# A change to a kernel

A Trainium2 kernel in raw Bass. Each change is traced through the code before it is run; then its result is given, and at the end why.

## The inputs

From the reference program:

~~~python
kernel_name = 'mk_xattn_ffn_d1_seqx_r8_2c07eb'
~~~

The reference program's inputs, by name, type and shape:

~~~text
x: float32 [16, 56, 256]
ctx_512: float32 [16, 1500, 64]
L0_xattn_Wq: float32 [256, 256]
L0_xattn_Wkv_expand: float32 [512, 64]
L0_xattn_Wout: float32 [256, 256]
L0_ffn_w_gate: float32 [1024, 256]
L0_ffn_w_up: float32 [1024, 256]
L0_ffn_w_down: float32 [256, 1024]
~~~

## The kernel

This version passes the check below. Parts that the changes do not touch are left out, as marked.

~~~python
from contextlib import ExitStack
from concourse import mybir
F32, BF16, F16 = mybir.dt.float32, mybir.dt.bfloat16, mybir.dt.float16
ALU = mybir.AluOpType
ACT = mybir.ActivationFunctionType
AX_X = mybir.AxisListType.X
P = 128
EPS = 1e-5
NEG = -3.0e38
MAGIC = 1.5 * 2.0 ** 23
CODED = MAGIC + 0x4600
NT_SLOT0 = 8
GU0 = NT_SLOT0
HT0 = GU0 + 2
DN0 = HT0 + 1
OP_SLOTS = [3, 4, 5, 6, 7, 8, 9]
AMAX_SLOTS = [4, 5, 6, 7, 8, 10, 11]
XQ_SLOTS = [5, 6, 7, 8, 10, 12, 13]
LN1_SLOTS = {-1: [1, 2], 0: [3], 1: [4], 2: [5], 3: [6]}
ABS_SLOTS = {(1, 'vector'): [0], (2, 'scalar'): [1], (3, 'scalar'): [2]}
MEAN_SLOTS = [2, 3, 4]
ROUND_SLOTS = [3, 3, 4, 4, 5, 5]
SIGN_SLOTS = [4, 4, 5, 5, 6, 6]
WARM_PRODUCTS = 9
WARM_MORE = {('wkvT', 1): 3, ('ctxT', 0): 1}
X_PARTS = [(0, 1), (1, 3), (3, 7)]
SYNC_LOADS = ['x0', 'ctx0', 'ctx1', 'x1', 'x2', 'f0', 'wo0', 'f1', 'f2']
ACT_LOADS = ['wkv0', 'ctx2', 'ctx3', 'wq0', 'tables']
K_FIRST, K_REST, K_ALL = (0, 1), (1, 4), (0, 4)
MISC_JOBS = {-1: [('wkvT', 0), ('wkvT', 1), ('ctxT', 0), ('wqT', 0), ('k', 0, K_FIRST, (0, 1)), ('xT', 0), ('q', 0, 1), ('ctxT', 1)],
             0: [('xT', 1), ('k', 0, K_REST, (0,)), ('k', 1, K_ALL, (0,)), ('k', 0, K_REST, (1,)), ('k', 1, K_ALL, (1,)),
                 ('q', 1, 2), ('v', 0), ('v', 2)],
             1: [('xT', 2), ('xT', 3), ('q', 2, 4)],
             2: [('v', 1), ('v', 3)],
             3: [('woT', 0), ('xT', 4), ('xT', 5), ('q', 4, 6)],
             4: [('xT', 6)],
             5: [('q', 6, 8)]}
VECTOR_READS = [('wkvT', 1), ('ctxT', 0), ('k', 0, K_FIRST, (0, 1)), ('k', 0, K_REST, (1,)), ('k', 1, K_ALL, (1,))]
SUB_BEHIND = {0: 2, 1: 2}
WIDE = [('k', 0, K_FIRST, (0, 1)), ('k', 0, K_REST, (0,)), ('k', 0, K_REST, (1,))]
KEY_GROUPS = [[], [(0, 2), (2, 4)]]
WIDENINGS = {2: [(1, 0, 0), (1, 1, 0)],
             3: [(1, 0, 1), (1, 1, 1)]}
ROUNDER = [('gpsimd', 'gpsimd'), ('gpsimd', 'gpsimd'), ('gpsimd', 'gpsimd'), ('gpsimd', 'gpsimd'), ('gpsimd', 'gpsimd'),
           ('gpsimd', 'gpsimd'), ('vector', 'gpsimd')]
FINISHER = ['gpsimd', 'gpsimd', 'gpsimd', 'gpsimd', 'gpsimd', 'vector', 'vector']
def xattn_ffn(nc, x, ctx_512, wq, wkv, wout, w_gate, w_up, w_down, out):
    B, S, C = x.shape
    L = ctx_512.shape[2]
    I = w_gate.shape[0]
    HD = 16
    R = 3
    NB = 4
    NH = C // HD
    T = B * S
    NT = T // P
    HALVES = C // P
    NP = B // 2
    PJ = NP // 2
    Q = 64
    RH = Q // HD
    HV = HD + 1
    CT = 2 * 2 * S
    KT = PJ * 2 * S
    VB = 4
    NC8 = I // P
    GC = 512
    NG = I // GC
    HC = GC // P
    WN = I * C
    WF = WN // P
    PIECE = 1024
    NPIECE = WF // PIECE
    SCALE = float(HD) ** -0.5
    assert T % P == 0 and S <= Q and HALVES == 2 and NG == 2 and KT <= 512 and NT == 7 and L == Q and NP == GU0
    SLOTS = DN0 + NT
    OP_AT = {s: t for t, s in enumerate(OP_SLOTS)}
    AMAX_AT = {s: t for t, s in enumerate(AMAX_SLOTS)}
    for slots in (OP_SLOTS, AMAX_SLOTS, MEAN_SLOTS, ROUND_SLOTS, SIGN_SLOTS):
        assert slots == sorted(slots)
    assert len(OP_AT) == len(AMAX_AT) == NT
    DV = 1
    assert [t for s in sorted(LN1_SLOTS) for t in LN1_SLOTS[s]] == list(range(DV, NT)) and max(LN1_SLOTS) <= OP_SLOTS[0]
    K_JOBS = [job for s in sorted(MISC_JOBS) for job in MISC_JOBS[s] if job[0] == "k"]
    Q_JOBS = [job for s in sorted(MISC_JOBS) for job in MISC_JOBS[s] if job[0] == "q"]
# ... lines 86 to 90 left out
    def ht_halves(t):
        return [("ht", t, 0), ("ht", t, 1)] if t == NT - 1 else [("ht", t, None)]
    misc_no = {job: n for n, job in enumerate(misc[-1])}
    for s in range(SLOTS):
# ... lines 95 to 103 left out
    def reader(job):
        return "vector" if job in VECTOR_READS else "scalar"
    with ExitStack() as ctx:
        def sb(name, shape, dt=F32):
            return ctx.enter_context(nc.sbuf_tensor(name, shape, dt))
        def sem(name):
            return ctx.enter_context(nc.semaphore(name))
        x_sb = sb("x_sb", [P, NT, C])
        ctx_sb = sb("ctx_sb", [2 * S, 2 * 2, 2 * L])
        wq_sb = sb("wq_sb", [P, HALVES, C])
        wkv_sb = sb("wkv_sb", [P, 4, L])
        wo_sb = sb("wo_sb", [P, HALVES, C])
        wf_sb = sb("wf_sb", [P, 3, WF])
# ... lines 117 to 119 left out
        woT = sb("woT", [P, HALVES, C])
        wkvT = sb("wkvT", [P, 2 * C])
        ctxT = sb("ctxT", [P, KT + Q - S])
        kT = sb("kT", [P, 2, HALVES, KT])
        k_wide = sb("k_wide", [P, 2, HALVES, RH, KT])
# ... lines 125 to 131 left out
        mx = sb("mx", [P, R, NH])
        ident = sb("ident", [P, P])
        ident_h = sb("ident_h", [P, P], F16)
        sel = sb("sel", [P, Q], BF16)
        causal = sb("causal", [P, S], BF16)
        head_mask = sb("head_mask", [P, 2 * RH])
        parity_mask = sb("parity_mask", [P, 2])
# ... lines 139 to 166 left out
        SC = ctx.enter_context(nc.psum_tensor("sc", [P, 4, 512], F32))
        MI = [ctx.enter_context(nc.psum_tensor(f"bank{i}", [P, 512], F32)) for i in range(NB)]
        x_in = [sem(f"x_in{i}") for i in range(len(X_PARTS))]
        ctx_in = sem("ctx_in")
        wkv_in, wq_in, wo_in = sem("wkv_in"), sem("wq_in"), sem("wo_in")
        wf_in = [sem(f"wf_in{i}") for i in range(3)]
        wt_in = [sem(f"wt_in{i}") for i in range(3)]
        out_done = sem("out_done")
        const_ready = sem("const_ready")
# ... lines 176 to 182 left out
        veps_first, rstd_first, xn_first = sem("veps_first"), sem("rstd_first"), sem("xn_first")
        kw_ready = [[sem(f"kw_ready{c}{g}") for g in range(len(KEY_GROUPS[c]))] for c in range(2)]
        misc_written = sem("misc_written")
        misc_read = [sem(f"misc_read{i}") for i in range(NB)]
        scores_written, sub_ready = sem("scores_written"), sem("sub_ready")
        rden_ready = sem("rden_ready")
        veps_ready, negm_ready, rstd_ready = sem("veps_ready"), sem("negm_ready"), sem("rstd_ready")
        y_ready = sem("y_ready")
        yint_ready = sem("yint_ready")
        asum_ready = [sem(f"asum_ready{w}") for w in range(3)]
        w_inv_ready = sem("w_inv_ready")
        w_int_ready, tern_ready = sem("w_int_ready"), sem("tern_ready")
        gu_written, silu_ready, h_ready = sem("gu_written"), sem("silu_ready"), sem("h_ready")
        gu_scale_ready = sem("gu_scale_ready")
        table_in_ready = sem("table_in_ready")
        warm_ready = sem("warm_ready")
        o_ready = sem("o_ready")
        r_ready = sem("r_ready")
        hint_ready = {(e, c): sem(f"hint_{e}{c}") for e in ("gpsimd", "vector") for c in range(NG)}
        def rounded(t, c):
            e = ROUNDER[t][c]
            return hint_ready[e, c], sum(ROUNDER[i][c] == e for i in range(t + 1))
        def wait_read(eng, *jobs):
            for bank in range(NB):
                counts = [misc_no[j] // NB + 1 for j in jobs if misc_no[j] % NB == bank]
                if counts:
                    eng.wait_ge(misc_read[bank], max(counts))
        def misc_read_at(job):
            return misc_read[misc_no[job] % NB], misc_no[job] // NB + 1
        def finished(t):
            if FINISHER[t] == "vector":
                return misc_read_at(("dn", t))
            return o_ready, FINISHER[:t + 1].count("gpsimd")
        CONSTS = ["ident", "minus_half", "head_mask", "sel", "causal", "ident_h"]
        def const(eng, name):
            eng.wait_ge(const_ready, CONSTS.index(name) + 1)
        def x_part(t):
            return next(i for i, (a, b) in enumerate(X_PARTS) if a <= t < b)
        def widen(eng, ops, c, hf, g):
            j0, j1 = KEY_GROUPS[c][g]
            cols = slice(2 * S * j0, 2 * S * j1)
            n = 2 * S * (j1 - j0)
            const(eng, "head_mask")
            wait_read(eng, *[job for job in K_JOBS if job[1] == c and job[2][0] <= j0 < job[2][1] and hf in job[3]])
            ops.tensor_tensor(k_wide[:, c, hf, :, cols], kT[:, c, hf, None, cols].to_broadcast([P, RH, n]),
                              head_mask[:, 0:RH, None].to_broadcast([P, RH, n]),
                              ALU.mult).then_inc(kw_ready[c][g], 1)
        x_v = x.rearrange("b s c -> (b s) c").rearrange("(t p) c -> p t c", p=P)
        out_v = out.rearrange("b s c -> (b s) c").rearrange("(t p) c -> p t c", p=P)
        def round_h(eng, ops, engine, t, c):
            if ROUNDER[t][c] != engine:
                return
            eng.wait_ge(r_ready, t + 1)
            if t >= 2:
                eng.wait_ge(misc_written, misc_no[("ht", t - 2, None)] + 1)
            ops.tensor_scalar(h_int[:, t % 2, c, :], h_sb[:, t % 3, GC * c:GC * c + GC], r_tok[:, 1, t:t + 1], CODED,
                              ALU.mult, ALU.add).then_inc(hint_ready[engine, c], 1)
        block = ctx.enter_context(nc.Block())
        def load(eng, name):
            kind, i = (name[:-1], int(name[-1])) if name[-1].isdigit() else (name, 0)
            if kind == "x":
                a, b = X_PARTS[i]
                eng.dma_start(x_sb[:, a:b, :], x_v[:, a:b, :]).then_inc(x_in[i], 16)
            elif kind == "ctx":
                eng.dma_start(ctx_sb[S // 2 * i:S // 2 * i + S // 2, :, :],
                              ctx_512[i::4, 0:S, :].rearrange("b (k e) l -> k b (e l)", e=2)).then_inc(ctx_in, 16)
            elif kind == "wkv":
                eng.dma_start(wkv_sb[:, :, :], wkv.rearrange("(p o) c -> p o c", o=4)).then_inc(wkv_in, 16)
            elif kind == "wq":
                eng.dma_start(wq_sb[:, :, :], wq.rearrange("(o p) c -> p o c", p=P)).then_inc(wq_in, 16)
            elif kind == "wo":
                eng.dma_start(wo_sb[:, :, :], wout.rearrange("(o p) c -> p o c", p=P)).then_inc(wo_in, 16)
            else:
                w = (w_gate, w_up, w_down)[i]
                eng.dma_start(wf_sb[:, i, :].rearrange("p (a c) -> p a c", c=w.shape[1]),
                              w.rearrange("(a p) c -> p a c", p=P)).then_inc(wf_in[i], 16)
        def read_misc(eng, copy, job):
            n = misc_no[job]
            kind, i = job[0], job[1]
            bank = MI[n % NB]
            eng.wait_ge(misc_written, n + 1)
            if kind == "wkvT":
                last = copy(wkvT[:, :].rearrange("l (p o) -> l o p", o=4)[:, 2 * i:2 * i + 2, :],
                            bank[:, 0:2 * P].rearrange("l (o p) -> l o p", o=2))
            elif kind == "ctxT":
                last = copy(ctxT[:, KT // 2 * i:KT // 2 * i + KT // 2].rearrange("l (k e) -> l e k", e=2),
                            bank[:, 0:KT // 2].rearrange("l (e k) -> l e k", e=2))
            elif kind == "k" and job in WIDE and reader(job) == "scalar":
                const(eng, "head_mask")
                (j0, j1), (hf,) = job[2:]
                for h in range(RH):
                    last = nc.scalar.activation(k_wide[:, i, hf, h, 2 * S * j0:2 * S * j1], bank[:, 0:2 * S * (j1 - j0)],
                                                ACT.Copy, scale=head_mask[:, h:h + 1])
            elif kind == "k" and job in WIDE:
                const(eng, "head_mask")
                (j0, j1), hfs = job[2:]
                width = 2 * S * (j1 - j0)
                for hf in job[3]:
                    last = nc.vector.tensor_tensor(k_wide[:, i, hf, :, 2 * S * j0:2 * S * j1],
                                                   bank[:, None, width * (hf - hfs[0]):width * (hf - hfs[0]) + width].to_broadcast([P, RH, width]),
                                                   head_mask[:, 0:RH, None].to_broadcast([P, RH, width]), ALU.mult)
            elif kind == "k":
                (j0, j1), hfs = job[2:]
                width = 2 * S * (j1 - j0)
                last = copy(kT[:, i, hfs[0]:hfs[-1] + 1, 2 * S * j0:2 * S * j1],
                            bank[:, 0:len(hfs) * width].rearrange("p (i k) -> p i k", i=len(hfs)))
            elif kind in ("wqT", "woT"):
                last = copy((wqT if kind == "wqT" else woT)[:, :, :],
                            bank[:, :].rearrange("p (i o) -> p i o", i=HALVES))
            elif kind == "xT":
                last = copy(xnT[:, :, P * i:P * i + P], bank[:, 0:C].rearrange("p (i o) -> p i o", i=HALVES))
            elif kind == "q":
                p0, p1 = job[1:]
                last = copy(qT[:, :, 2 * p0:2 * p1, 0:S],
                            bank[:, 0:2 * CT * (p1 - p0) // 2].rearrange("p (i b q) -> p i b q", i=HALVES, q=S), scale=SCALE)
            elif kind == "v":
                eng.wait_ge(pads_ready, 1)
                for par in range(2):
                    last = copy(v_wide[:, VB * i:VB * i + VB, :, HV * par:HV * par + HD],
                                bank[:, :].rearrange("p (b h d) -> p b h d", b=VB, d=HD),
                                scale=parity_mask[:, par:par + 1])
            elif kind == "mean":
                last = copy(w_scale[:, i:i + 1], bank[:, 0:1], bias=EPS)
            elif kind == "tr":
                if i >= 2:
                    eng.wait_ge(misc_written, misc_no[("pv", i - 2)] + 1)
                n0 = 4 * 2 * S * job[2]
                last = nc.scalar.activation(pT[:, i % 2, n0:n0 + 4 * 2 * S].rearrange("p (m b q) -> p m b q", m=4, b=2),
                                            bank[:, :].rearrange("p (m b q) -> p m b q", m=4, b=2)[:, :, :, 0:S], ACT.Exp)
            elif kind == "aT":
                last = copy(attnT[:, :, 2 * S * i:2 * S * i + 2 * S].rearrange("p i (b q) -> p i b q", b=2),
                            bank[:, 0:C].rearrange("p (i b q) -> p i b q", i=HALVES, b=2)[:, :, :, 0:S])
            elif kind == "xqT":
                codes = bank[:, :].bitcast(F16)[:, 0:C].rearrange("p (i o) -> p i o", i=HALVES)
                last = copy(xqT[:, i, :, :], codes, scale=256.0, bias=-1536.0)
            elif kind == "ht":
                if i >= 2:
                    eng.wait_ge(misc_written, misc_no[("dn", i - 2)] + 1)
                c0, c1 = (0, NC8) if job[2] is None else (HC * job[2], HC * job[2] + HC)
                codes = bank[:, :].bitcast(F16)[:, 0:P * (c1 - c0)]
                last = copy(hT[:, i % 2, c0:c1, :], codes.rearrange("p (c q) -> p c q", q=P), scale=256.0, bias=-1536.0)
            last.then_inc(misc_read[n % NB], 1)
        @block.sync
        def _(sp):
            for name in SYNC_LOADS:
                load(sp, name)
            for w in range(3):
                dst = wT[:, w, :, :, :].rearrange("p a k o -> p (a k) o") if w < 2 else \
                    wdT[:, :, :, :].rearrange("p k c o -> p (k c) o")
                sp.wait_ge(tern_ready, NPIECE * (w + 1))
                sp.dma_start_transpose(dst, tern[:, w, :]).then_inc(wt_in[w], 16)
            for t in range(NT):
                sp.wait_ge(*finished(t))
                sp.dma_start(out_v[:, t, :], o_sb[:, t, :]).then_inc(out_done, 16)
            sp.wait_ge(out_done, 16 * NT)
        @block.gpsimd
        def _(pool):
            def done(ins):
                ins.then_inc(const_ready, 1)
            def diagonal(ap, base, cols):
                return nc.gpsimd.affine_select(out=ap, in_=ap, compare_op=ALU.not_equal, fill=1.0, base=base,
                                               pattern=[[-1, cols]], channel_multiplier=1)
            own = sem("pool_chain")
            n = [0]
            def link(ins):
                n[0] += 1
                ins.then_inc(own, 1)
                pool.wait_ge(own, n[0])
            link(nc.gpsimd.memset(ident[:, :], 0.0))
            done(diagonal(ident[:, :], 0, P))
            done(nc.gpsimd.memset(minus_half[:, :], -0.5))
            link(nc.gpsimd.memset(head_mask[:, :], 1.0))
            link(nc.gpsimd.affine_select(out=head_mask[:, :], in_=head_mask[:, :], compare_op=ALU.is_ge, fill=0.0,
                                         base=0, pattern=[[-HD, 2 * RH]], channel_multiplier=1))
            link(nc.gpsimd.affine_select(out=head_mask[:, :], in_=head_mask[:, :], compare_op=ALU.is_ge, fill=0.0,
                                         base=HD - 1, pattern=[[HD, 2 * RH]], channel_multiplier=-1))
            done(nc.gpsimd.tensor_tensor(head_mask[:, 0:RH], head_mask[:, 0:RH], head_mask[:, RH:2 * RH], ALU.add))
            link(nc.gpsimd.memset(sel[:, :], 0.0))
            link(diagonal(sel[:, :], 0, Q))
            done(diagonal(sel[:, :], -Q, Q))
            link(nc.gpsimd.memset(causal[:, :], 0.0))
            link(nc.gpsimd.affine_select(out=causal[0:Q, :], in_=causal[0:Q, :], compare_op=ALU.is_ge, fill=NEG,
                                         base=0, pattern=[[-1, S]], channel_multiplier=1))
            done(nc.gpsimd.affine_select(out=causal[Q:, :], in_=causal[Q:, :], compare_op=ALU.is_ge, fill=NEG,
                                         base=0, pattern=[[-1, S]], channel_multiplier=1))
            const(pool, "causal")
            link(nc.gpsimd.memset(ident_h[:, :], 0.0))
            done(diagonal(ident_h[:, :], 0, P))
            def moments_to_factors(i):
                pool.wait_ge(mv_ready, i + 1)
                nc.gpsimd.tensor_scalar(veps[:, i:i + 1], mv[:, i:i + 1, 1], 1.0, EPS,
                                        ALU.mult, ALU.add).then_inc(veps_ready, 1)
                nc.gpsimd.tensor_scalar(negm[:, i:i + 1], mv[:, i:i + 1, 0], -1.0, 1.0,
                                        ALU.mult, ALU.mult).then_inc(negm_ready, 1)
            def power(i):
                pool.wait_ge(veps_ready, i + 1 - DV)
                nc.gpsimd.tensor_tensor(rstd[:, i:i + 1], veps[:, i:i + 1], minus_half[:, 0:1],
                                        ALU.pow).then_inc(rstd_ready, 1)
            def normalise(i, t, dst, ready):
                pool.wait_ge(negm_ready, i + 1 - DV)
                pool.wait_ge(rstd_ready, i + 1 - DV)
                nc.gpsimd.tensor_scalar(dst, x_sb[:, t, :], negm[:, i:i + 1], rstd[:, i:i + 1],
                                        ALU.add, ALU.mult).then_inc(ready, 1)
            def first_layer_norm(s):
                for t in LN1_SLOTS.get(s, []):
                    moments_to_factors(t)
                    power(t)
                    if t >= 4:
                        pool.wait_ge(misc_written, misc_no[("xT", t - 4)] + 1)
                    normalise(t, t, xn_sb[:, t % 4, :], xn_ready)
            for t in range(DV):
                pool.wait_ge(veps_first, t + 1)
                nc.gpsimd.tensor_tensor(rstd[:, t:t + 1], veps[:, t:t + 1], minus_half[:, 0:1],
                                        ALU.pow).then_inc(rstd_first, 1)
            first_layer_norm(-1)
            def widen_k(s):
                for c, hf, g in WIDENINGS.get(s, []):
                    widen(pool, nc.gpsimd, c, hf, g)
            def second_variance(s):
                if s in OP_AT:
                    moments_to_factors(NT + OP_AT[s])
            def second_rstd(s):
                if s in OP_AT:
                    power(NT + OP_AT[s])
            def second_layer_norm(s):
                if s in OP_AT:
                    t = OP_AT[s]
                    if t >= 2:
                        pool.wait_ge(y_amax_ready, t - 1)
                        pool.wait_ge(yint_ready, t - 1)
                    normalise(NT + t, t, y_sb[:, t % 2, :], yn_ready)
            def round_tokens(s):
                if s in AMAX_AT:
                    t = AMAX_AT[s]
                    pool.wait_ge(y_ready, t + 1)
                    if t >= 2:
                        pool.wait_ge(misc_written, misc_no[("xqT", t - 2)] + 1)
                    nc.gpsimd.tensor_scalar(y_int[:, t % 2, :], y_sb[:, t % 2, :], r_tok[:, 0, t:t + 1], CODED,
                                            ALU.mult, ALU.add).then_inc(yint_ready, 1)
            def round_weights(s):
                for i in range(3 * NPIECE):
                    if s == ROUND_SLOTS[i]:
                        w, c = divmod(i, NPIECE)
                        pool.wait_ge(w_inv_ready, w + 1)
                        piece = wf_sb[:, w, PIECE * c:PIECE * c + PIECE]
                        nc.gpsimd.tensor_scalar(piece, piece, w_inv[:, w:w + 1], MAGIC, ALU.mult,
                                                ALU.add).then_inc(w_int_ready, 1)
            def round_gated(s, c):
                t = s - GU0
                if 0 <= t < NT:
                    round_h(pool, nc.gpsimd, "gpsimd", t, c)
            def add_residual(s):
                t = s - DN0
                if 0 <= t < NT and FINISHER[t] != "vector":
                    wait_read(pool, ("dn", t))
                    nc.gpsimd.tensor_tensor(o_sb[:, t, :], o_sb[:, t, :], x_sb[:, t, :],
                                            ALU.add).then_inc(o_ready, 1)
            for s in range(NT_SLOT0):
                widen_k(s)
                first_layer_norm(s)
                round_tokens(s)
                second_variance(s)
                second_rstd(s)
                second_layer_norm(s)
                round_weights(s)
            for s in range(NT_SLOT0, SLOTS):
                round_tokens(s)
                second_variance(s)
                second_rstd(s)
                second_layer_norm(s)
                round_gated(s, 0)
                round_gated(s, 1)
                add_residual(s)
        @block.scalar
        def _(act):
            def load_tables(function):
                nc.scalar.activation(table_out[:, :], table_in[:, :], function)
            for name in ACT_LOADS:
# ... lines 461 to 463 left out
                else:
                    load(act, name)
            def copy(dst, src, scale=1.0, bias=0.0):
                return nc.scalar.activation(dst, src, ACT.Copy, scale=scale, bias=bias)
            for job in misc[-1]:
                if reader(job) == "scalar":
                    read_misc(act, copy, job)
            def read_misc_banks(s, first, last):
                jobs = [job for job in misc[s] if reader(job) == "scalar"]
                for job in jobs[first:last]:
                    read_misc(act, copy, job)
            def read_attention(u):
                if 0 <= u < NP:
                    read_misc(act, copy, ("aT", u))
            def exponentials(s):
                u = s - 1
                if 0 <= u < NP:
                    read_misc(act, copy, ("tr", u, 0))
                    read_misc(act, copy, ("tr", u, 1))
                if u == NP - 1:
                    load_tables(ACT.Silu)
            def sum_magnitudes(s):
                for w in ABS_SLOTS.get((s, "scalar"), []):
                    act.wait_ge(wf_in[w], 16)
                    nc.scalar.activation(tern[:, w, :], wf_sb[:, w, :], ACT.Abs,
                                         accum_out=asum[:, w:w + 1]).then_inc(asum_ready[w], 1)
            def ternary_signs(s):
                for i in range(3 * NPIECE):
                    if s == SIGN_SLOTS[i]:
                        act.wait_ge(w_int_ready, i + 1)
                        w, c = divmod(i, NPIECE)
                        cols = slice(PIECE * c, PIECE * c + PIECE)
                        nc.scalar.activation(tern[:, w, cols], wf_sb[:, w, cols], ACT.Sign,
                                             bias=minus_magic[:, :]).then_inc(tern_ready, 1)
            def silu_gate(s, c):
                t = s - GU0
                if 0 <= t < NT:
                    act.wait_ge(gu_scale_ready, t + 1)
                    j = 4 * t + 2 * c
                    act.wait_ge(gu_written, j + 1)
                    if t >= 2:
                        act.wait_ge(h_ready, NG * (t - 2) + c + 1)
                    nc.scalar.activation(g_sb[:, t % 2, GC * c:GC * c + GC], SC[:, j % 4, :], ACT.Silu,
                                         scale=s_out[:, 0, t:t + 1]).then_inc(silu_ready, 1)
            def read_gated(s):
                if 0 <= s - HT0 < NT:
                    read_misc(act, copy, ht_halves(s - HT0)[0])
            def scale_down_product(s):
                t = s - DN0
                if 0 <= t < NT and FINISHER[t] != "vector":
                    n = misc_no[("dn", t)]
                    act.wait_ge(misc_written, n + 1)
                    act.wait_ge(dn_scale_ready, t + 1)
                    nc.scalar.activation(o_sb[:, t, :], MI[n % NB][:, 0:C], ACT.Copy,
                                         scale=s_out[:, 2, t:t + 1]).then_inc(misc_read[n % NB], 1)
# ... lines 519 to 536 left out
        def _(dve):
            def copy(dst, src, scale=None, bias=None):
                if bias is not None:
                    return nc.vector.tensor_scalar(dst, src, 1.0 if scale is None else scale, bias, ALU.mult, ALU.add)
                if scale is not None:
                    return nc.vector.tensor_scalar(dst, src, scale, 1.0, ALU.mult, ALU.mult)
                return nc.vector.tensor_copy(dst, src)
            nc.vector.memset(table_in[:, :], 0.0).then_inc(table_in_ready, 1)
            nc.vector.memset(warm[:, :], 0.0).then_inc(warm_ready, 1)
# ... lines 546 to 551 left out
            nc.vector.memset(qT[:, :, :, S:], 0.0)
            nc.vector.memset(ctxT[:, KT:], 0.0)
            nc.vector.memset(pT[:, :, NH // 2 * 2 * S:], 1.0)
            nc.vector.memset(shifted[:, :, :, S:], NEG).then_inc(pads_ready, 1)
            def ln1_moments(first, last):
                for t in range(first, last):
                    dve.wait_ge(x_in[x_part(t)], 16)
                    nc.vector.bn_stats(stats[:, t, :], x_sb[:, t, :]).then_inc(stats_ready, 1)
                for t in range(first, last):
                    dve.wait_ge(stats_ready, t + 1)
                    nc.vector.bn_aggr(mv[:, t, :], stats[:, t, :]).then_inc(mv_ready, 1)
            def scores_of(u):
                b = 2 * (u % 2)
                return SC[:, b:b + 2, 0:2 * CT].rearrange("p r (h k) -> p r h k", k=S)
            for t in range(DV):
                ln1_moments(t, t + 1)
# ... lines 568 to 574 left out
            for job in misc[-1]:
                if reader(job) == "vector":
                    read_misc(dve, copy, job)
            nc.vector.memset(mean_w[:, :], 1.0 / WN).then_inc(pads_ready, 1)
            for t in LN1_SLOTS[-1]:
                ln1_moments(t, t + 1)
            def read_misc_banks(s, first, last):
                jobs = [job for job in misc[s] if reader(job) == "vector"]
                for job in jobs[first:last]:
                    read_misc(dve, copy, job)
            def sum_magnitudes(s):
                for w in ABS_SLOTS.get((s, "vector"), []):
                    dve.wait_ge(wf_in[w], 16)
                    nc.vector.tensor_reduce(asum[:, w:w + 1], wf_sb[:, w, :], axis=AX_X, op=ALU.add,
                                            apply_absolute_value=True).then_inc(asum_ready[w], 1)
            def score_maxima(s):
                u = s
                if u < NP:
                    dve.wait_ge(scores_written, u + 1)
                    nc.vector.tensor_reduce(mx[:, u % R, :].rearrange("p (r h) -> p r h", r=2), scores_of(u), axis=AX_X,
                                            op=ALU.max).then_inc(max_ready, 1)
            def subtract_maxima(s):
                u = s
                if u < NP:
                    dve.wait_ge(max_ready, u + 1)
                    if u >= R:
                        dve.wait_ge(misc_written, misc_no[("tr", u - R, 1)] + 1)
                    nc.vector.tensor_tensor(shifted[:, u % R, :, 0:S].rearrange("p (r h) k -> p r h k", r=2),
                                            scores_of(u),
                                            mx[:, u % R, :].rearrange("p (r h) -> p r h", r=2)[:, :, :, None]
                                            .to_broadcast([P, 2, NH // 2, S]),
                                            ALU.subtract).then_inc(sub_ready, 1)
            def divide_by_sums(u):
                if 0 <= u < NP:
                    n = misc_no[("pv", u)]
                    sums = MI[n % NB][:, 0:NH * HV].rearrange("p (h d) -> p h d", h=NH)
                    dve.wait_ge(misc_written, n + 1)
                    nc.vector.reciprocal(rden[:, u % 2, :, None], sums[:, :, HD:HV]).then_inc(rden_ready, 1)
                    dve.wait_ge(rden_ready, u + 1)
                    if u >= 2:
                        dve.wait_ge(misc_written, misc_no[("aT", u - 2)] + 1)
                    nc.vector.tensor_tensor(attn[:, u % 2, :].rearrange("p (h d) -> p h d", h=NH), sums[:, :, 0:HD],
                                            rden[:, u % 2, :, None].to_broadcast([P, NH, HD]),
                                            ALU.mult).then_inc(misc_read[n % NB], 1)
            def first_moments(s):
                for t in LN1_SLOTS.get(s, []):
                    ln1_moments(t, t + 1)
            def add_attention(s):
                if s in OP_AT:
                    t = OP_AT[s]
                    n = misc_no[("op", t)]
                    dve.wait_ge(misc_written, n + 1)
                    nc.vector.tensor_tensor(x_sb[:, t, :], MI[n % NB][:, 0:C], x_sb[:, t, :],
                                            ALU.add).then_inc(misc_read[n % NB], 1)
            def second_stats(s):
                if s in OP_AT:
                    t = OP_AT[s]
                    wait_read(dve, ("op", t))
                    nc.vector.bn_stats(stats[:, NT + t, :], x_sb[:, t, :]).then_inc(stats_ready, 1)
            def second_moments(s):
                if s in OP_AT:
                    t = OP_AT[s]
                    dve.wait_ge(stats_ready, NT + t + 1)
                    nc.vector.bn_aggr(mv[:, NT + t, :], stats[:, NT + t, :]).then_inc(mv_ready, 1)
            def token_maxima(s):
                if s in AMAX_AT:
                    t = AMAX_AT[s]
                    dve.wait_ge(yn_ready, t + 1)
                    nc.vector.tensor_reduce(amax[:, 0, t:t + 1], y_sb[:, t % 2, :], axis=AX_X, op=ALU.max,
                                            apply_absolute_value=True).then_inc(y_amax_ready, 1)
            def token_scales(s):
                if s in AMAX_AT:
                    t = AMAX_AT[s]
                    dve.wait_ge(y_amax_ready, t + 1)
                    nc.vector.tensor_scalar(s_tok[:, 0, t:t + 1], amax[:, 0, t:t + 1], 1.0 / 127.0, EPS,
                                            ALU.mult, ALU.add).then_inc(y_scale_ready, 1)
            def invert_token_scales(s):
                if s in AMAX_AT:
                    t = AMAX_AT[s]
                    dve.wait_ge(y_scale_ready, t + 1)
                    nc.vector.reciprocal(r_tok[:, 0, t:t + 1], s_tok[:, 0, t:t + 1]).then_inc(y_ready, 1)
            def gate_up_scales(s):
                if s in AMAX_AT:
                    t = AMAX_AT[s]
                    dve.wait_ge(y_scale_ready, t + 1)
                    wait_read(dve, ("mean", 0), ("mean", 1))
                    nc.vector.tensor_tensor(s_out[:, 0:2, t], w_scale[:, 0:2], s_tok[:, 0, t:t + 1].to_broadcast([P, 2]),
                                            ALU.mult).then_inc(gu_scale_ready, 1)
            def invert_weight_scale(s):
                for w in range(3):
                    if s == MEAN_SLOTS[w]:
                        wait_read(dve, ("mean", w))
                        nc.vector.reciprocal(w_inv[:, w:w + 1], w_scale[:, w:w + 1]).then_inc(w_inv_ready, 1)
            def gate_times_up(s, c):
                t = s - GU0
                if 0 <= t < NT:
                    j = 4 * t + 2 * c + 1
                    cols = slice(GC * c, GC * c + GC)
                    dve.wait_ge(gu_written, j + 1)
                    dve.wait_ge(silu_ready, NG * t + c + 1)
                    if t >= 3:
                        dve.wait_ge(*rounded(t - 3, c))
                    nc.vector.scalar_tensor_tensor(h_sb[:, t % 3, cols], SC[:, j % 4, :], s_out[:, 1, t:t + 1],
                                                   g_sb[:, t % 2, cols], ALU.mult, ALU.mult).then_inc(h_ready, 1)
            def gated_maxima(s):
                t = s - GU0
                if 0 <= t < NT:
                    dve.wait_ge(h_ready, NG * (t + 1))
                    nc.vector.tensor_reduce(amax[:, 1, t:t + 1], h_sb[:, t % 3, :], axis=AX_X, op=ALU.max,
                                            apply_absolute_value=True).then_inc(h_amax_ready, 1)
            def gated_scales(s):
                t = s - GU0
                if 0 <= t < NT:
                    dve.wait_ge(h_amax_ready, t + 1)
                    nc.vector.tensor_scalar(s_tok[:, 1, t:t + 1], amax[:, 1, t:t + 1], 1.0 / 127.0, EPS,
                                            ALU.mult, ALU.add).then_inc(h_scale_ready, 1)
            def invert_gated_scales(s):
                t = s - GU0
                if 0 <= t < NT:
                    dve.wait_ge(h_scale_ready, t + 1)
                    nc.vector.reciprocal(r_tok[:, 1, t:t + 1], s_tok[:, 1, t:t + 1]).then_inc(r_ready, 1)
                    wait_read(dve, ("mean", 2))
                    nc.vector.tensor_tensor(s_out[:, 2, t:t + 1], s_tok[:, 1, t:t + 1], w_scale[:, 2:3],
                                            ALU.mult).then_inc(dn_scale_ready, 1)
            def round_gated(s, c):
                t = s - GU0
                if 0 <= t < NT:
                    round_h(dve, nc.vector, "vector", t, c)
            def read_last_gated(s):
                if s - HT0 == NT - 1:
                    read_misc(dve, copy, ("ht", NT - 1, 1))
            def add_down_product(s):
                t = s - DN0
                if 0 <= t < NT:
                    if FINISHER[t] != "vector":
                        return
                    n = misc_no[("dn", t)]
                    dve.wait_ge(misc_written, n + 1)
                    dve.wait_ge(dn_scale_ready, t + 1)
                    nc.vector.scalar_tensor_tensor(o_sb[:, t, :], MI[n % NB][:, 0:C], s_out[:, 2, t:t + 1],
                                                   x_sb[:, t, :], ALU.mult, ALU.add).then_inc(misc_read[n % NB], 1)
# ... lines 716 to 730 left out
                invert_weight_scale(s)
            for s in range(NT_SLOT0, SLOTS):
                if s == NT_SLOT0:
                    divide_by_sums(s - 2)
                token_maxima(s)
                add_attention(s)
                token_scales(s)
                second_stats(s)
                gate_up_scales(s)
                invert_token_scales(s)
                second_moments(s)
                read_misc_banks(s, 0, None)
                if s == NT_SLOT0:
                    divide_by_sums(s - 1)
                gate_times_up(s, 0)
                gate_times_up(s, 1)
                gated_maxima(s)
                gated_scales(s)
                invert_gated_scales(s)
                round_gated(s, 0)
                round_gated(s, 1)
                read_last_gated(s)
                add_down_product(s)
        @block.tensor
        def _(pe):
            def mm(*a, **k):
                return nc.tensor.matmul(*a, **k)
            def take_bank(job):
                n = misc_no[job]
                if n >= NB:
                    pe.wait_ge(misc_read[n % NB], n // NB)
                return MI[n % NB]
            def write_values(i):
                jobs = [("v", i), ("v", i + 2)]
                assert misc_no[jobs[1]] == misc_no[jobs[0]] + 1
                wait_read(pe, ("wkvT", 0), ("wkvT", 1), ("ctxT", 0), ("ctxT", 1))
                pe.wait_ge(pads_ready, 1)
                both = [take_bank(job) for job in jobs]
                wv = wkvT[:, C:2 * C].rearrange("l (h e d) -> l e h d", e=2, d=HD)
                for b in range(VB):
                    c0 = S * (VB * i + b)
                    for half in range(2):
                        rows = slice(Q * half, Q * half + Q)
                        for par in range(2):
                            last = mm(both[half][Q * par:Q * par + Q, P * b:P * b + P], ctxT[rows, c0:c0 + Q],
                                      wv[rows, par, :, :], start=True, stop=True)
                            if b == VB - 1 and par == 1:
                                last.then_inc(misc_written, 1)
            def write_misc(job):
                kind, i = job[0], job[1]
                if kind == "v":
                    if i < 2:
                        write_values(i)
                    return
                bank = take_bank(job)
                if kind == "wkvT":
                    const(pe, "ident")
                    pe.wait_ge(wkv_in, 16)
                    for o in range(2):
                        for c in range(2):
                            last = mm(bank[Q * c:Q * c + Q, P * o:P * o + P], wkv_sb[:, 2 * i + o, :], ident[:, :],
                                      start=True, stop=True)
                elif kind == "ctxT":
                    pe.wait_ge(ctx_in, 64)
                    for e in range(2):
                        for c in range(2):
                            last = mm(bank[Q * c:Q * c + Q, 2 * S * e:2 * S * e + 2 * S],
                                      ctx_sb[:, 2 * c + i, L * e:L * e + L], ident[0:2 * S, 0:2 * S], start=True, stop=True)
                elif kind == "k":
                    rows = slice(Q * i, Q * i + Q)
                    (j0, j1), hfs = job[2:]
                    n = 2 * S * (j1 - j0)
                    wait_read(pe, ("wkvT", 0), ("wkvT", 1), ("ctxT", 0), *[("ctxT", 1)] * (j1 > 2))
                    for k, hf in enumerate(hfs):
                        last = mm(bank[:, n * k:n * k + n], wkvT[rows, P * hf:P * hf + P],
                                  ctxT[rows, 2 * S * j0:2 * S * j1], start=True, stop=True)
                elif kind in ("wqT", "woT"):
                    pe.wait_ge(wq_in if kind == "wqT" else wo_in, 16)
                    w = wq_sb if kind == "wqT" else wo_sb
                    for a in range(HALVES):
                        for o in range(HALVES):
                            last = nc.tensor.transpose(bank[:, C * a + P * o:C * a + P * o + P],
                                                       w[:, o, P * a:P * a + P], ident[:, :])
                elif kind == "xT":
                    if i < DV:
                        pe.wait_ge(xn_first, i + 1)
                    else:
                        pe.wait_ge(xn_ready, i + 1 - DV)
                    for a in range(HALVES):
                        last = nc.tensor.transpose(bank[:, P * a:P * a + P], xn_sb[:, i % 4, P * a:P * a + P],
                                                   ident[:, :])
                elif kind == "q":
                    p0, p1 = job[1:]
                    n = 2 * S * (p1 - p0)
                    t = (2 * S * p1 - 1) // P
                    wait_read(pe, ("wqT", 0), *[("xT", n) for n in range(t + 1)])
                    for o in range(HALVES):
                        for a in range(HALVES):
                            last = mm(bank[:, n * o:n * o + n], wqT[:, a, P * o:P * o + P],
                                      xnT[:, a, 2 * S * p0:2 * S * p1], start=(a == 0), stop=(a == HALVES - 1))
                elif kind == "mean":
                    pe.wait_ge(pads_ready, 2)
                    pe.wait_ge(asum_ready[i], 1)
                    last = mm(bank[:, 0:1], mean_w[:, :], asum[:, i:i + 1], start=True, stop=True)
                elif kind == "xqT":
                    pe.wait_ge(yint_ready, i + 1)
                    const(pe, "ident_h")
                    codes = y_int[:, i % 2, :].bitcast(F16)
                    for a in range(HALVES):
                        last = nc.tensor.transpose(bank[:, :].bitcast(F16)[:, P * a:P * a + P],
                                                   codes[:, 2 * P * a:2 * P * a + 2 * P:2], ident_h[:, :])
                last.then_inc(misc_written, 1)
            def scores(s):
                u = s
                if u >= NP:
                    return
                c, j = divmod(u, PJ)
                b = 2 * (u % 2)
                if u >= 2:
                    pe.wait_ge(sub_ready, u - 1)
                if u == 0:
                    const(pe, "causal")
                    pe.wait_ge(pads_ready, 1)
                wait_read(pe, *[job for job in Q_JOBS if job[1] == u])
                wait_read(pe, *[job for job in WIDE if job[1] == c and job[2][0] <= j < job[2][1]])
                for g, (j0, _) in enumerate(KEY_GROUPS[c]):
                    if j0 == j:
                        pe.wait_ge(kw_ready[c][g], sum(cg == (c, g) for ws in WIDENINGS.values() for cg in [(w[0], w[2]) for w in ws]))
                for r in range(2):
                    rows = slice(Q * r, Q * r + Q)
                    for par in range(2):
                        out_ = SC[Q * par:Q * par + Q, b + r, 0:2 * CT].rearrange("p (h k) -> p h k", k=S)
                        mm(out_, sel[rows, :], causal[rows, None, :].to_broadcast([Q, 2 * RH, S]), start=True, stop=False)
                for hf in range(HALVES):
                    for r in range(2):
                        rows = slice(Q * r, Q * r + Q)
                        for par in range(2):
                            c0 = S * (2 * j + par)
                            out_ = SC[Q * par:Q * par + Q, b + r, CT * hf:CT * hf + CT]
                            last = mm(out_.rearrange("p (h k) -> p h k", k=S), qT[rows, hf, 2 * u + par, :],
                                      k_wide[rows, c, hf, :, c0:c0 + S], start=False, stop=(hf == HALVES - 1))
                last.then_inc(scores_written, 1)
            def transpose_scores(s):
                u = s - 1
                if 0 <= u < NP:
                    pe.wait_ge(sub_ready, u + 1)
                    for r in range(2):
                        bank = take_bank(("tr", u, r))
                        for m in range(4):
                            h0 = 2 * RH * r + 2 * m
                            last = nc.tensor.transpose(bank[:, P * m:P * m + P],
                                                       shifted[:, u % R, h0:h0 + 2, :].rearrange("p h k -> p (h k)"),
                                                       ident[:, :])
                        last.then_inc(misc_written, 1)
            def products_with_v(s):
                u = s - 1
                if 0 <= u < NP:
                    bank = take_bank(("pv", u))
                    wait_read(pe, ("tr", u, 0), ("tr", u, 1), ("v", u // 2))
                    for m in range(NH // 2):
                        r, hf, e = m // 4, m % 4 // 2, m % 2
                        jp = 4 * hf + 2 * r + e
                        for par in range(2):
                            c0 = 2 * S * m + S * par
                            last = mm(bank[Q * par:Q * par + Q, 2 * HV * jp:2 * HV * jp + 2 * HV], pT[:, u % 2, c0:c0 + Q],
                                      v_wide[:, 2 * u + par, jp, :], start=True, stop=True)
                    last.then_inc(misc_written, 1)
            def transpose_attention(u):
                if 0 <= u < NP:
                    bank = take_bank(("aT", u))
                    wait_read(pe, ("pv", u))
                    for a in range(HALVES):
                        last = nc.tensor.transpose(bank[:, P * a:P * a + P], attn[:, u % 2, P * a:P * a + P], ident[:, :])
                    last.then_inc(misc_written, 1)
            def gate_up(s, c):
                t = s - GU0
                if 0 <= t < NT:
                    for w in range(2):
# ... lines 909 to 917 left out
                        for a in range(HALVES):
                            last = mm(SC[:, j % 4, :], xqT[:, t, a, :], wT[:, w, HC * c:HC * c + HC, a, :],
                                      start=(a == 0), stop=(a == HALVES - 1))
                        last.then_inc(gu_written, 1)
            def warm_up(n):
                for _ in range(n):
                    mm(SC[:, 3, :], warm[:, 0:P], warm[:, :], start=True, stop=True)
            pe.wait_ge(warm_ready, 1)
            warm_up(WARM_PRODUCTS)
            for job in misc[-1]:
                write_misc(job)
                warm_up(WARM_MORE.get(job, 0))
            def misc_products(s):
                for job in misc[s]:
                    write_misc(job)
            def output_projection(s):
                if s in OP_AT:
                    t = OP_AT[s]
                    need = (P * (t + 1) - 1) // (2 * S)
                    bank = take_bank(("op", t))
                    wait_read(pe, ("woT", 0), *[("aT", u) for u in range(need + 1)])
                    for a in range(HALVES):
                        last = mm(bank[:, 0:C], attnT[:, a, P * t:P * t + P], woT[:, a, :],
                                  start=(a == 0), stop=(a == HALVES - 1))
                    last.then_inc(misc_written, 1)
            def transpose_gated(s):
                t = s - HT0
                if 0 <= t < NT:
                    jobs = ht_halves(t)
                    for h in range(NG):
# ... lines 948 to 951 left out
                        for c in range(HC):
                            c0 = P * c + (GC * h if len(jobs) == 1 else 0)
                            last = nc.tensor.transpose(codes_out[:, c0:c0 + P], codes[:, 2 * P * c:2 * P * c + 2 * P:2],
                                                       ident_h[:, :])
                        if h >= NG - len(jobs):
                            last.then_inc(misc_written, 1)
            def down_projection(s):
                t = s - DN0
                if 0 <= t < NT:
                    bank = take_bank(("dn", t))
                    if t == 0:
                        pe.wait_ge(wt_in[2], 16)
                    for c in range(NC8):
                        if c % HC == 0 and c // HC < len(ht_halves(t)):
                            wait_read(pe, ht_halves(t)[c // HC])
                        last = mm(bank[:, 0:C], hT[:, t % 2, c, :], wdT[:, :, c, :],
                                  start=(c == 0), stop=(c == NC8 - 1))
                    last.then_inc(misc_written, 1)
# ... lines 970 to 989 left out
_INS = ["x", "ctx_512", "L0_xattn_Wq", "L0_xattn_Wkv_expand", "L0_xattn_Wout",
        "L0_ffn_w_gate", "L0_ffn_w_up", "L0_ffn_w_down"]
_OUTS = [((16, 56, 256), "float32")]
def kernel(**inputs):
# ... lines 994 to 999 left out
    for name in _INS:
        a = _np.ascontiguousarray(inputs[name])
        arrays[f"in_{name}_dram"] = a
        args.append(nc.dram_tensor(f"in_{name}_dram", a.shape, _mybir.dt.from_np(a.dtype), kind="ExternalInput").ap())
    for i, (shape, dtype) in enumerate(_OUTS):
        dt = _mybir.dt.from_np(_np.dtype(dtype))
        args.append(nc.dram_tensor(f"out_{i}_dram", shape, dt, kind="ExternalOutput").ap())
    xattn_ffn(nc, *args)
    r = _run(nc, [arrays], core_ids=[0])
    return r.results[0]["out_0_dram"]
~~~

## The check

Each version is built for the chip and then run in the instruction-level simulator with its race detector on. The run must end, and the outputs must be finite and agree with the reference within bounds. A version can fail by a data race, a semaphore race, a deadlock, NaN or inf, wrong values, a read of memory that it has not written, or a refusal by the build. The simulator fills memory that was never written with NaN and refuses most reads of bytes that still belong to an earlier tile.

## Change 1, to the kernel above

~~~diff
--- before.py
+++ after.py
@@ -24,7 +24,7 @@
 WARM_PRODUCTS = 9
 WARM_MORE = {('wkvT', 1): 3, ('ctxT', 0): 1}
 X_PARTS = [(0, 1), (1, 3), (3, 7)]
-SYNC_LOADS = ['x0', 'ctx0', 'ctx1', 'x1', 'x2', 'f0', 'wo0', 'f1', 'f2']
+SYNC_LOADS = ['x0', 'ctx0', 'ctx1', 'hold', 'x1', 'x2', 'f0', 'wo0', 'f1', 'f2']
 ACT_LOADS = ['wkv0', 'ctx2', 'ctx3', 'wq0', 'tables']
 K_FIRST, K_REST, K_ALL = (0, 1), (1, 4), (0, 4)
 MISC_JOBS = {-1: [('wkvT', 0), ('wkvT', 1), ('ctxT', 0), ('wqT', 0), ('k', 0, K_FIRST, (0, 1)), ('xT', 0), ('q', 0, 1), ('ctxT', 1)],
@@ -240,6 +240,9 @@
         block = ctx.enter_context(nc.Block())
         def load(eng, name):
             kind, i = (name[:-1], int(name[-1])) if name[-1].isdigit() else (name, 0)
+            if kind == "hold":
+                eng.wait_ge(wkv_in, 16)
+                return
             if kind == "x":
                 a, b = X_PARTS[i]
                 eng.dma_start(x_sb[:, a:b, :], x_v[:, a:b, :]).then_inc(x_in[i], 16)
@@ -262,8 +265,7 @@
             bank = MI[n % NB]
             eng.wait_ge(misc_written, n + 1)
             if kind == "wkvT":
-                last = copy(wkvT[:, :].rearrange("l (p o) -> l o p", o=4)[:, 2 * i:2 * i + 2, :],
-                            bank[:, 0:2 * P].rearrange("l (o p) -> l o p", o=2))
+                last = copy(wkvT[:, C * i:C * i + C], bank[:, 0:C])
             elif kind == "ctxT":
                 last = copy(ctxT[:, KT // 2 * i:KT // 2 * i + KT // 2].rearrange("l (k e) -> l e k", e=2),
                             bank[:, 0:KT // 2].rearrange("l (e k) -> l e k", e=2))
@@ -365,9 +367,6 @@
                                          base=0, pattern=[[-1, S]], channel_multiplier=1))
             done(nc.gpsimd.affine_select(out=causal[Q:, :], in_=causal[Q:, :], compare_op=ALU.is_ge, fill=NEG,
                                          base=0, pattern=[[-1, S]], channel_multiplier=1))
-            const(pool, "causal")
-            link(nc.gpsimd.memset(ident_h[:, :], 0.0))
-            done(diagonal(ident_h[:, :], 0, P))
             def moments_to_factors(i):
                 pool.wait_ge(mv_ready, i + 1)
                 nc.gpsimd.tensor_scalar(veps[:, i:i + 1], mv[:, i:i + 1, 1], 1.0, EPS,
@@ -394,6 +393,9 @@
                 pool.wait_ge(veps_first, t + 1)
                 nc.gpsimd.tensor_tensor(rstd[:, t:t + 1], veps[:, t:t + 1], minus_half[:, 0:1],
                                         ALU.pow).then_inc(rstd_first, 1)
+            const(pool, "causal")
+            link(nc.gpsimd.memset(ident_h[:, :], 0.0))
+            done(diagonal(ident_h[:, :], 0, P))
             first_layer_norm(-1)
             def widen_k(s):
                 for c, hf, g in WIDENINGS.get(s, []):
@@ -786,9 +788,9 @@
                 if kind == "wkvT":
                     const(pe, "ident")
                     pe.wait_ge(wkv_in, 16)
-                    for o in range(2):
+                    for o in range(4):
                         for c in range(2):
-                            last = mm(bank[Q * c:Q * c + Q, P * o:P * o + P], wkv_sb[:, 2 * i + o, :], ident[:, :],
+                            last = mm(bank[Q * c:Q * c + Q, o:C:4], wkv_sb[:, o, :], ident[:, Q * i:Q * i + Q],
                                       start=True, stop=True)
                 elif kind == "ctxT":
                     pe.wait_ge(ctx_in, 64)
@@ -800,7 +802,7 @@
                     rows = slice(Q * i, Q * i + Q)
                     (j0, j1), hfs = job[2:]
                     n = 2 * S * (j1 - j0)
-                    wait_read(pe, ("wkvT", 0), ("wkvT", 1), ("ctxT", 0), *[("ctxT", 1)] * (j1 > 2))
+                    wait_read(pe, ("wkvT", 0), ("ctxT", 0), *[("ctxT", 1)] * (j1 > 2))
                     for k, hf in enumerate(hfs):
                         last = mm(bank[:, n * k:n * k + n], wkvT[rows, P * hf:P * hf + P],
                                   ctxT[rows, 2 * S * j0:2 * S * j1], start=True, stop=True)
~~~

### Trace

1. The diff, hunk by hunk.
- Hunk 1: `'hold'` enters `SYNC_LOADS` after `ctx1`; SP queue.
- Hunk 2: `load` handles `"hold"` with `eng.wait_ge(wkv_in, 16)`; semaphore `wkv_in`.
- Hunk 3: the `wkvT` reader becomes `copy(wkvT[:, C*i:C*i+C], bank[:, 0:C])`; `wkvT`, `MI[0]`, `MI[1]`.
- Hunks 4 and 5: `const(pool, "causal")` and the two `ident_h` instructions move behind the `rstd_first` loop; `const_ready`, `pool_chain`, `veps_first`.
- Hunk 6: the `wkvT` matmuls become four `o` trips, output `bank[Q*c:Q*c+Q, o:C:4]`, moving operand `ident[:, Q*i:Q*i+Q]`.
- Hunk 7: the `k` jobs stop waiting on `("wkvT", 1)`; `misc_read[1]`.

2. Constants. B=16, S=56, C=256, L=Q=64, KT=448, NB=4, DV=1. With `misc[-1]` in the order of `MISC_JOBS[-1]`: wkvT0 n=0 (bank 0), wkvT1 n=1 (bank 1), ctxT0 n=2, wqT n=3, k-first n=4 (bank 0), xT0 n=5 (bank 1), q n=6, ctxT1 n=7. The lines that build `misc` are left out.

3. Hold. `load` parses `"hold"`: the last character is not a digit, so kind is `"hold"`. Can SP wait for ever? `wkv_in` is raised by 16 only by `wkv0`, first in `ACT_LOADS`, and that branch of `load` has no wait. Part of the ACT loop is left out; it concerns the branch other than `load(act, name)`, and `wkv0` precedes `tables`. One DMA raises this semaphore, so 16 can be met in one way only. PE also waits at 16; a `wait_ge` changes no value. `x1`, `x2`, `f0`… are merely issued later, and their readers wait on `x_in`, `wf_in`, `wo_in`.

4. What the new matmuls compute. The load is `wkv.rearrange("(p o) c -> p o c", o=4)`, so `wkv_sb[p, o, l] = wkv[4p+o, l]`. With `lhsT = wkv_sb[:, o, :]` (128×64) and `rhs = ident[:, 64i:64i+64]`, `out[l, n] = wkv_sb[64i+n, o, l] = wkv[256i+4n+o, l]`. The slice `o:256:4` has 64 columns for each o in 0..3, and element n lands in column 4n+o. So bank column j holds `wkv[256i+j, l]`. Samples: i=0, o=0, n=0 gives column 0, row 0; i=0, o=2, n=10 gives column 42, row 42; i=1, o=3, n=63 gives column 255, row 511. All 256 columns are written on partitions 0–63 (c=0) and 64–127 (c=1).

5. The reader. `wkvT[:, 256i+j] = bank[:, j] = wkv[256i+j, l]`. In the old code, `wkvT[l, 4p+o] = wkv[4p+o, l]`, which is the same table: column r holds row r. Job 0 now fills columns 0–255 and job 1 columns 256–511, shapes [128, 256] on both sides, fp32, from PSUM by ScalarE (job 0) and VectorE (job 1, in `VECTOR_READS`).

6. Written-bits under interleaved outputs. Does a later `start=True` spoil earlier columns? The Trainium skill, "PSUM — Partial Sum Buffer", states that a first matmul clears the bits and not the data over its bank and quadrants, that unwritten bytes keep their data, and that a strided output sets bits only on the columns it addresses. Each of the eight matmuls has `start=True, stop=True` and overwrites; nothing accumulates. The same page warns about stepped outputs for transposes of 1- or 2-byte elements; these are fp32 `matmul` outputs. It calls non-contiguous PSUM patterns slow for matmuls, a cost in time. The span is under 1 KiB within one bank; output start partitions 0 and 64 are legal column tiles; the contraction covers all 128 rows, so no two row tiles meet in the bank. Whether the builder accepts step 4 on a matmul output is not shown, and it stays a residual risk.

7. The removed wait. Does a `k` job read bytes of job 1? It reads `wkvT[rows, P*hf:P*hf+P]`, hf in {0, 1}: columns 0–127 and 128–255, all written by job 0, whose copy raises `misc_read[0]` to 1. `wait_read(pe, ("wkvT", 0), ("ctxT", 0), ...)` waits `misc_read[0] >= 1` and `misc_read[2] >= 1`. Meanwhile VectorE writes columns 256–511, disjoint bytes. Rows 0–63 (i=0) and 64–127 (i=1) are both covered by that copy.

8. Readers of the upper half. `write_values` reads `wkvT[:, C:2*C]` and keeps `wait_read(pe, ("wkvT", 0), ("wkvT", 1), ...)`.

9. What else did the removed wait order? Reuse of bank 1: xT0 (n=5) passes `take_bank`, `misc_read[1] >= 5 // 4 = 1`, before writing `MI[1]`. The k-first job writes bank 0 after `misc_read[0] >= 1`. Is each `misc_read` count unambiguous? On bank 1 the first increment is VectorE's copy of n=1; the second is ScalarE's copy of n=5, which waits `misc_written >= 6`, raised only after PE waited for the first. The `misc_written` increments ride on `last` matmuls, and the Trainium skill, "TensorE: Matmul & The Clock Gate", states that matmuls start and end in program order. ScalarE reads `MI[0]` while PE writes `MI[1]`: different banks.

10. The moved `ident_h` block, counts. `done` order: ident 1, minus_half 2, head_mask 3, sel 4, causal 5, ident_h 6, as in `CONSTS`. `const(pool, "causal")` moves with the block, so increment 6 follows 5. `link` still counts `own` in sequence, and the memset is waited on before `diagonal`.

11. What did the old position order for the `pow`? The loop `for t in range(DV)` reads `minus_half[:, 0:1]` and previously came after `const_ready >= 5`. Now no `const` wait precedes it. The writer is `done(nc.gpsimd.memset(minus_half...))`. After it Pool issues `link(memset(head_mask))` and waits `own >= 2`, then five more links up to `own >= 8`; a recount gives ident 1, head_mask 2–4, sel 5–6, causal 7–8, so six more. These waits are on later instructions of the same engine. The Trainium skill, "GPSIMD Engine Reference", states that core k serves partitions 16k to 16k+15 of every instruction, begins the next one once its share of the previous is done, and that completion needs all eight cores. Its warning concerns reads of partitions another core wrote; here each partition of `minus_half` is read by the core that wrote it. The head_mask memset completing on all cores therefore follows every core's share of the `minus_half` memset, and `pool.wait_ge(own, n[0])` stands between writer and reader.

12. Neighbours of the `pow`. Before it is the `affine_select` on `causal[Q:]`, disjoint from `rstd`, `veps`, `minus_half`. `veps` is covered by `veps_first >= 1`. `power(t)` in `first_layer_norm(-1)` still follows `const_ready >= 5`.

13. A cycle through `veps_first`? `ident_h` now waits on it. VectorE's `ln1_moments(0, 1)` needs only `x_in[0]`, loaded before the hold; the lines raising `veps_first` are left out. The only printed `const(pe, "ident_h")` is in `xqT`, which first waits on `yint_ready` from Pool's later `round_tokens`. `xn_first` can arrive no later than before, since the `pow` moved earlier.

14. Weighing. Values match the old layout, the dropped wait guarded bytes the `k` jobs no longer share with job 1, and the hold has a free producer. The riskiest new access is the `pow` read of `minus_half`, closed by the `link` waits on `pool_chain`; next is the strided matmul output, complete in all 256 columns before `misc_written` rises. No certain fault appears; a race report on `minus_half` or a refusal of the stride is possible but less likely. The forecast is a pass.

Verdict before the run: it passes the check (chance of passing: 80 in 100).

### Result

The version failed with a data race.

~~~text
RaceCondition: Serialization hazard (Pool instruction with Q7 core 0 reading SBUF partitions 64-79 then Pool instruction with Q7 core 4 reading SBUF partitions 64-79): the earlier instruction is Pool instruction #18 and engine Pool is only synchronized with Pool instructions through #17 when the current instruction issues; two Q7 cores both reading, or both writing, the same 16 SBUF partitions at the same time can corrupt data and hang the Pool engine (seen on trn2 hardware). Make the Pool engine wait for the earlier instruction's completion before it issues the current one.
Earlier instruction:
I-113 :  PL TensorScalarAffineSelect out=[dt.bfloat16@causal_set+3584:[[56, 64], [1, 56]]] in=[R[Pool_val_-10374682_114], dt.bfloat16@causal_set+3584:[[56, 64], [1, 56]]] base=0 pattern=[[-1, 56]] channel_multiplier=1 compare_op=AluOpType.is_ge fill_value=nan  update:S[const_ready]++1
Current instruction:
I-117 :  PL TensorTensor wait:S[veps_first]>=1 out=[dt.float32@rstd_set:[[14, 128], [1, 1]]] in=[dt.float32@veps_set:[[14, 128], [1, 1]], dt.float32@minus_half_set:[[2, 128], [1, 1]]] op=AluOpType.pow  update:S[rstd_first]++1
~~~

## Trying a fix

The earlier instruction, I-113, is the last `causal` `affine_select`, with its operand at `causal[Q:, :]`. Its cores are counted from partition 64, so core 0 handles partitions 64-79. The current one, I-117, is the `pow` into `rstd`, whose operands start at partition 0, so core 4 handles 64-79. The `affine_select` is wrapped in `done`, not `link`: it raises `const_ready` to 5 and Pool waits on nothing for it. The `pow` waits only for `veps_first`; the last `pool_chain` wait covers instructions through #17. Formerly `const(pool, "causal")` stood before the `pow`. Change 1 moved it behind the loop with the `ident_h` block. The bytes being disjoint does not help. A repair can wait for `const_ready >= 5` before the loop; restoring that line there leaves `ident_h` late. No other printed Pool compute operand starts off partition 0 without a following wait.

~~~diff
--- before.py
+++ after.py
@@ -390,9 +390,9 @@
                         pool.wait_ge(misc_written, misc_no[("xT", t - 4)] + 1)
                     normalise(t, t, xn_sb[:, t % 4, :], xn_ready)
+            const(pool, "causal")
             for t in range(DV):
                 pool.wait_ge(veps_first, t + 1)
                 nc.gpsimd.tensor_tensor(rstd[:, t:t + 1], veps[:, t:t + 1], minus_half[:, 0:1],
                                         ALU.pow).then_inc(rstd_first, 1)
-            const(pool, "causal")
             link(nc.gpsimd.memset(ident_h[:, :], 0.0))
             done(diagonal(ident_h[:, :], 0, P))
~~~

Five `done` increments precede the wait, so it can be met, and the value 5 requires the `causal[Q:, :]` instruction to have completed before the `pow` issues. It also covers `minus_half`. The sixth increment, from `ident_h`, still comes after the wait. All later Pool operands start at partition 0, so core ownership agrees. The remaining risk is a fault that the early stop hid, chiefly the step-4 matmul outputs or the dropped `("wkvT", 1)` wait. A pass is likely. Chance of passing: 89 in 100.

The patched version passed the check.

The run confirms that waiting for `const_ready >= 5` before the `pow` loop removes the reported hazard, and the patched version passed (not run on a chip). The patch cures the fault: Pool now waits for the earlier instruction itself to complete. It gives up only the overlap of the first `pow` with the end of the `causal` work; `ident_h` stays behind the loop. The hold, the strided matmul outputs and the dropped `("wkvT", 1)` wait passed together, and none was tested alone.

## Why change 1 failed

The deciding rule comes from the message: two Q7 cores must not both read, or both write, the same 16 partitions at once, whatever the bytes. The Trainium skill, "GPSIMD Engine Reference", adds that consecutive Pool instructions are no barrier between cores. Before the change, `const(pool, "causal")` directly behind the `affine_select` supplied the order. The message states corruption and hangs seen on trn2; no chip run of this version is shown.

The trace in hindsight. Step 12 visited the pair and closed it wrongly: "Before it is the `affine_select` on `causal[Q:]`, disjoint from `rstd`, `veps`, `minus_half`." It assumed that disjoint bytes make two unordered Pool instructions safe.

Step 11 noted that "no `const` wait precedes it" but asked only what the wait did for `minus_half`. It took core k as serving partitions 16k to 16k+15 "of every instruction", without testing that for an operand starting at partition 64. That is false for such an operand: the cores are counted from its start partition, so core k handles partitions start+16k to start+16k+15.

The printed code showed the signs. `causal[Q:, :]` is the only printed Pool operand that does not start at partition 0, it ends in `done` rather than `link`, and `const(pool, "causal")` followed it although the next instruction, the `ident_h` memset, shares no bytes with `causal`.

Step 14 ranked the `minus_half` read as riskiest, for a missing order behind its writer, yet the hazard lay with the instruction just before the `pow`. The `link` count of 8 in step 11 is correct, and the patched version passed with the strided matmul output that step 14 ranked next.

To carry over. When a Pool self-wait is moved or removed, compare each Pool compute instruction that no remaining wait covers with those issued after it. Count the cores from the start partition of each operand. If both instructions read, or both write, the same 16 partitions through different cores, as the starts 64 and 0 bring about here, the later one must be ordered behind the earlier one's completion, even where the bytes are disjoint.
